# A change to a kernel

A Trainium2 kernel in raw Bass. Each change is traced through the code before it is run; then its result is given, and at the end why.

## The inputs

From the reference program:

~~~python
kernel_name = 'mk_prb_d1_jaxref_r8_db2e30'
~~~

The reference program's inputs, by name, type and shape:

~~~text
L0_attn_x: float32 [32, 256, 128]
L0_attn_ln1_g: float32 [128]
L0_attn_ln1_b: float32 [128]
L0_attn_ln2_g: float32 [128]
L0_attn_ln2_b: float32 [128]
L0_attn_rms_in_w: float32 [128]
L0_attn_Wq: float32 [128, 128]
L0_attn_Wk: float32 [128, 128]
L0_attn_Wv: float32 [128, 256]
L0_attn_conv_q_w: float32 [128, 4]
L0_attn_conv_k_w: float32 [128, 4]
L0_attn_conv_v_w: float32 [256, 4]
L0_attn_Wa: float32 [128, 4]
L0_attn_dt_bias: float32 [4]
L0_attn_A_log: float32 [4]
L0_attn_Wb: float32 [128, 4]
L0_attn_Wg: float32 [128, 256]
L0_attn_o_norm_w: float32 [64]
L0_attn_Wo: float32 [256, 128]
L0_attn_W2: float32 [128, 128]
L0_attn_b2: float32 [128]
L0_ffn_shared_up: float32 [2, 64, 128]
L0_ffn_shared_down: float32 [2, 128, 64]
L0_ffn_routed_up: float32 [16, 64, 128]
L0_ffn_routed_down: float32 [16, 128, 64]
L0_ffn_router_w: float32 [16, 128]
~~~

## The kernel

This version passes the check below. Parts that the changes do not touch are left out, as marked.

~~~python
from contextlib import ExitStack
import concourse.bass as bass
from concourse import mybir
F32 = mybir.dt.float32
BF16 = mybir.dt.bfloat16
ALU = mybir.AluOpType
ACT = mybir.ActivationFunctionType
AX = mybir.AxisListType
P = 128
T = 256
SEQ = 4
N = SEQ * T
TILES = N // P
HALF = 512
C = 32
NC_SEQ = T // C
NCH = N // C
# ... lines 18 to 25 left out
LN_EPS = 1e-5
EPS = 1e-6
G_LEAST = -200.0
C_IDENT, C_MEAN, C_HEAD, C_HEADQ, C_LATER, C_UPTO, C_BEFORE = 0, 128, 256, 384, 512, 640, 672
C_COLS = C_BEFORE + C
W_Q, W_K, W_V, W_G, W_AB = 0, 128, 256, 512, 768
W_COLS = W_AB + 2 * H
(V_LN1G, V_LN1B, V_LN2G, V_LN2B, V_RMS, V_ON0, V_ON1, V_B2, V_CONV) = (0, 1, 2, 3, 4, 5, 6, 7, 8)
V_COLS = V_CONV + 4 * TAPS
HB = C // 2
STEPS = [(hf, m) for hf in range(2) for m in range(BLKS)]
NSTEPS = len(STEPS)
# ... lines 38 to 44 stand in the diff
def _jobs(groups):
    dense, mixed = [], []
    def features(g):
        dense.extend((name, g, hf) for name in ("xnT", "xsT") for hf in range(2))
    def steps(r, places):
        mixed.extend(("up", *step_at(r, i, groups)) for i in places if step_at(r, i, groups))
    def post(p, *names):
        mixed.extend((name, p, hf) for name in names for hf in range(2))
    features(0)
    for r in range(groups + 1):
        if r >= 2:
            post(r - 2, "w2")
        steps(r, (0,))
        if r >= 2:
            post(r - 2, "final")
        steps(r, range(1, NSTEPS))
        if r >= 1:
            post(r - 1, "enc", "h2T")
        if r == groups:
            post(r - 1, "w2", "final")
# ... lines 65 to 72 stand in the diff
        if r + 1 < groups:
            features(r + 1)
        dense += [("ogate", r, b, hf) for b in range(2) for hf in range(2)] + [("mergeX", r), ("mergeZ", r)]
    return dense, mixed
BANKS_A, BANKS_U = (0, 1, 2), (3, 4)
BANK_Y, BANK_CHAIN, BANK_O = 5, 6, 7
def build(nc, x, consts, sel_in, wproj_in, wup_in, wdown_in, wo_in, w2_in, router_in, vecs_in, rowb_in,
          out, scr_a, scr_t):
    groups = x.shape[0] // N
    ctx = ExitStack()
    with ctx:
        def sb(name, shape, dt=F32):
# ... lines 85 to 89 left out
            def at(self, g, k):
                return g * self.per + (self.first + k)
        def chunks(ap):
            return ap.rearrange("p (c i) -> p c i", i=C)
# ... lines 94 to 113 left out
        xin = sb("xin", [P, TILES, P])
# ... lines 115 to 121 left out
        conv = sb("conv", [P, 4, N])
        brow = sb("brow", [P, NCH, C])
        decay = sb("decay", [P, NCH, C])
        fromst = sb("fromst", [P, NCH, C])
# ... lines 126 to 154 left out
        gateT = sb("gateT", [P, P])
# ... lines 156 to 159 left out
        kg = sb("kg", [P, NCH, C])
        qg = sb("qg", [P, NCH, C])
        kend = sb("kend", [P, NCH, C])
# ... lines 163 to 182 left out
        pmask, am, lane_t = chunks(pmask), chunks(am), chunks(lane_t)
        xin_flat = xin[:, :, :].rearrange("p t d -> p (t d)")
        xs, at, gcol = tiles(xin_flat), chunks(xin_flat), chunks(rl[:, 0, :])
        mcum = chunks(hT[:, :])
        gb = rl[:, :, :].rearrange("p k (t h r) -> p k t h r", h=H, r=C)
        ttb0 = chunks(rl[:, 1, :])
        lane_a = chunks(rl[:, 0, :])
        rl_flat = rl[:, :, :].rearrange("p k n -> p (k n)")
        def diagonal(flat, at_):
            two = flat[:, at_:at_ + 2 * (HB * C + HB)].rearrange("p (b r) -> p b r", b=2)
            return two[:, :, 0:HB * C].rearrange("p b (l i) -> p b l i", i=C)
        diag_a, diag_t = diagonal(rl_flat, 0), diagonal(raw_, 3 * N)
        at_turned, inv_turned = chunks(raw_[:, N:2 * N]), chunks(raw_[:, 2 * N:3 * N])
        merge_x = raw_[:, 3 * N:3 * N + NCH * HB].rearrange("p (c i) -> p c i", i=HB)
        kcol, bcol = chunks(sq[:, 0, :]), chunks(sq[:, 1, :])
        wproj_raw = conv[:, 0, 0:W_COLS]
        wo_raw = tiles(conv[:, 2, 0:2 * P])
# ... lines 200 to 210 left out
        dense, mixed = _jobs(groups)
        bank_at = {job: (BANKS_A[n % 3], n // 3) for n, job in enumerate(dense)}
# ... lines 213 to 227 left out
        xn_ready = Signal("xn_ready", 1)
# ... lines 229 to 245 left out
        kq_ready = Signal("kq_ready", 2)
        mcum_ready = Signal("mcum_ready", 1)
        mask_ready = Signal("masked_decay_ready", 2)
        at_ready = Signal("at_ready", 4)
# ... lines 250 to 257 left out
        scaled_ready = Signal("scaled_kq_ready", 3)
        kcol_ready = Signal("kcol_ready", 1)
# ... lines 260 to 267 left out
        o_full = Signal("o_full", NC_SEQ)
# ... lines 269 to 292 left out
        def copied(g, name, *rest):
            b, n = bank_at[(name, g, *rest)]
            return free[b].sem, n + 2
# ... lines 296 to 299 left out
        def bc_last(ap, n):
            return ap.unsqueeze(len(ap.shape)).broadcast_to([*ap.shape, n])
# ... lines 302 to 310 left out
        def step(r, i):
            return step_at(r, i, groups)
        def hid_at(p, n):
            return (p * NSTEPS + n) % DEPTH
        last_p = groups - 1
        block = ctx.enter_context(nc.Block())
        @block.sync
        def _(sp):
# ... lines 319 to 341 left out
            def store(p):
                sp.wait_ge(*copied(p, "final", 1))
                sp.dma_start(out[p * N:(p + 1) * N, :].rearrange("(t p) d -> p t d", p=P), xx2) \
                    .then_inc(y_stored.sem, 16)
            def load_next(g):
                sp.wait_ge(*copied(g, "xsT", 1))
# ... lines 348 to 353 left out
            def store_gate(g):
                sp.wait_ge(*copied(g, "gateT"))
                sp.dma_start(gate_scr[g % 2].rearrange("t e n -> (t e) n"), gateT[:]).then_inc(gate_stored.sem, 16)
# ... lines 357 to 369 left out
            def load_behind(r, i):
                if step(r, i) and step(r, i)[1] in ROUTED:
                    q, n = step(r, i)
                    q, at_ = divmod(q * len(ROUTED) + gated(n) - 1 + DEPTH, len(ROUTED))
                    if q < groups:
                        load_gate(q, at_)
            def round_(r):
                p, g = r - 1, r
                if g < groups:
                    load_again(g)
                if g + 1 < groups:
                    load_next(g)
# ... lines 382 to 388 stand in the diff
                                load_gate(0, at_)
                    if i == 10 and g < groups:
                        relayout(g)
                    if i == 16 and g < groups:
                        relayout_back(g)
                    load_behind(r, i)
            load(0)
            for r in range(groups + 1):
                round_(r)
            store(last_p)
            sp.wait_ge(y_stored.sem, 16 * groups + 1)
        @block.gpsimd
        def _(pool):
# ... lines 402 to 404 left out
            def front(g, link):
                pool.wait_ge(stats1.sem, stats1.at(g, 1))
                link(rsqrt_into(rstd[:, :], mv[:, :, 1], lnw[:, 0, :], K_LNEPS, link))
                link(pool.tensor_tensor(lnw[:, 1, :], mv[:, :, 1], rstd[:, :], ALU.mult))
                link(pool.tensor_tensor(lnw[:, 2, :], lnw[:, 1, :], rstd[:, :], ALU.mult))
                rsqrt_into(rs2[:, :], lnw[:, 2, :], lnw[:, 3, :], K_LNEPS, link).then_inc(rstd1_ready.sem, 1)
            def masks(g, link):
                pool.wait_ge(conv_ready.sem, conv_ready.at(g, 2))
                pool.wait_ge(*copied(g, "decay", 1))
                pool.tensor_tensor(pmask, decay[:], bc_mid(cst[:, C_UPTO:C_UPTO + C], NCH), ALU.mult) \
                    .then_inc(mask_ready.sem, 1)
                pool.wait_ge(*copied(g, "brow", 1))
# ... lines 417 to 432 stand in the diff
                    .then_inc(orr_ready.sem, 1)
            def out_gate(p, c):
                pool.wait_ge(oT_ready.sem, oT_ready.at(p, c + 1))
                for v2 in range(2):
                    ins = pool.tensor_tensor(bchunk(og, v2, c), bchunk(og, v2, c), bchunk(ogate, v2, c), ALU.mult)
                ins.then_inc(og_ready.sem, 1)
            def tail(p, link):
                pool.wait_ge(stats2.sem, stats2.at(p, 1))
                rsqrt_into(rstd2[:, :], mv2[:, :, 1], lnw2[:, :], K_LNEPS, link).then_inc(rstd2_ready.sem, 1)
            def sums(p):
                pool.wait_ge(y_evac.sem, y_evac.at(p, 2))
                pool.tensor_tensor(xx2, x2, xres_[p % 2][:], ALU.add).then_inc(xx2_ready.sem, 1)
            def norm_scales(g):
                n = [0]
                def link(ins):
                    n[0] += 1
                    ins.then_inc(pool_n.sem, 1)
                    pool.wait_ge(pool_n.sem, pool_n.at(g, n[0]))
                front(g, link)
                assert n[0] == pool_n.per, n
            def round_(r):
                p, g, after = (q if 0 <= q < groups else None for q in (r - 1, r, r + 1))
                chain = {"a": 0, "b": 0}
                def link_a(ins):
                    chain["a"] += 1
                    ins.then_inc(pool_a.sem, 1)
                    pool.wait_ge(pool_a.sem, pool_a.at(g, chain["a"]))
                def link_b(ins):
                    chain["b"] += 1
# ... lines 462 to 481 stand in the diff
                if g is not None:
                    assert chain["a"] == pool_a.per, chain
                if p is not None:
                    assert chain["b"] == pool_b.per, chain
            norm_scales(0)
            for r in range(groups + 1):
                round_(r)
        @block.scalar
        def _(act):
            act.wait_ge(loaded.sem, 144)
            act.wait_ge(cst_ready.sem, 1)
            act.activation(exp_a[:], rowb[:, 2 * H:3 * H], ACT.Exp).then_inc(cst_ready.sem, 1)
            def project(g, b4):
                for hf in range(2):
# ... lines 496 to 499 left out
                    act.activation(half(conv[:, b4, :], hf), bank(g, "qkv", b4, hf), ACT.Copy, scale=w) \
                        .then_inc(emptied(g, "qkv", b4, hf), 1)
            def exp_of(g, name, dst):
                for hf in range(2):
                    act.wait_ge(*full_of(g, name, hf))
                    act.activation(dst[:, 16 * hf:16 * hf + 16, :], chunks(bank(g, name, hf)), ACT.Exp) \
                        .then_inc(emptied(g, name, hf), 1)
            def normalise_again(g):
# ... lines 508 to 510 left out
                act.wait_ge(xn_ready.sem, xn_ready.at(g, 1))
                for t in range(TILES):
                    ins = act.activation(xs[:, t, :], xn_[g % 3][:, t, :], ACT.Copy, scale=rs2[:, t:t + 1])
                ins.then_inc(xs_ready.sem, 1)
            def features(g):
# ... lines 516 to 519 left out
                for hf in range(2):
                    act.wait_ge(*full_of(g, "xsT", hf))
                    act.activation(half(hT, hf), bank(g, "xsT", hf), ACT.Identity,
                                   scale=vecs[:, V_LN1G:V_LN1G + 1], bias=vecs[:, V_LN1B:V_LN1B + 1]) \
                        .then_inc(emptied(g, "xsT", hf), 1)
            def feature_squares(g):
                if g:
                    act.wait_ge(scaled_ready.sem, scaled_ready.at(g - 1, 3))
                for hf in range(2):
                    act.wait_ge(*copied(g, "xsT", hf))
                    act.activation(half(sq[:, 0, :], hf), half(hT, hf), ACT.Square).then_inc(hsq_ready.sem, 1)
            def rms(g):
# ... lines 532 to 536 left out
                act.wait_ge(*copied(g, "rms", 0))
                act.wait_ge(*copied(g, "rms", 1))
                act.activation(rl[:, 0, :], rl[:, 0, :], ACT.Exp, scale=-0.5).then_inc(rms_ready.sem, 1)
            def small_exps(g, link):
                act.preload_act_table_set("natural_log_exp_and_others")
                act.wait_ge(*copied(g, "router"))
                act.activation(er[:], lsh[:], ACT.Exp).then_inc(er_ready.sem, 1)
                act.wait_ge(*copied(g, "ab"))
                link(act.activation(zabs[:], zab[:], ACT.Abs))
                act.activation(zexp[:], zabs[:], ACT.Exp, scale=-1.0).then_inc(zexp_ready.sem, 1)
                act.wait_ge(zexp_ready.sem, zexp_ready.at(g, 1))
                act.activation(zln[:], zexp[:, :, 0:H], ACT.Ln, bias=k_(K_ONE)).then_inc(zexp_ready.sem, 1)
            def silu(g, b4):
                act.wait_ge(conv_ready.sem, conv_ready.at(g, b4 + 1))
                act.activation(conv[:, b4, :], conv[:, b4, :], ACT.Silu).then_inc(act_ready.sem, 1)
            def squares(g, b2):
                act.wait_ge(act_ready.sem, act_ready.at(g, b2 + 1))
                act.activation(sq[:, b2, :], conv[:, b2, :], ACT.Square).then_inc(sq_ready.sem, 1)
            def slot(g, c, link):
                if c == 0:
                    rms(g)
                if c == 1:
                    small_exps(g, link)
                    project(g, 0)
                if c == 2:
                    project(g, 1)
                    for hf in range(2):
# ... lines 564 to 576 stand in the diff
                if c == 4:
                    project(g, 2)
                    norms(g)
                    project(g, 3)
                if c == 5:
                    silu(g, 2)
                    silu(g, 3)
            def norms(g):
                act.preload_act_table_set("natural_log_exp_and_others")
                for b2 in range(2):
                    for hf in range(2):
                        act.wait_ge(*full_of(g, "l2", b2, hf))
                        act.activation(half(rl[:, b2, :], hf), bank(g, "l2", b2, hf), ACT.Ln,
                                       bias=k_(K_EPSQ if b2 == 0 else K_EPS)).then_inc(emptied(g, "l2", b2, hf), 1)
                    act.wait_ge(*copied(g, "l2", b2, 0))
                    act.wait_ge(*copied(g, "l2", b2, 1))
                    act.activation(rl[:, b2, :], rl[:, b2, :], ACT.Exp, scale=-0.5).then_inc(rl2_ready.sem, 1)
            def keep_pt(p, g):
                act.wait_ge(*copied(g, "pairs", 3))
                if p is not None:
                    act.wait_ge(o_full.sem, o_full.at(p, NC_SEQ))
                act.activation(pt[:], pmask, ACT.Copy).then_inc(pt_ready.sem, 1)
            def merge(g):
                act.wait_ge(*full_of(g, "mergeX"))
                act.activation(merge_x, bank(g, "mergeX").rearrange("p (c i) -> p c i", i=HB), ACT.Copy) \
# ... lines 602 to 619 left out
            def o_copy(p, c):
                act.wait_ge(o_full.sem, o_full.at(p, c + 1))
                act.activation(bseq(o, c), by_seq(BANK_O), ACT.Copy).then_inc(o_ready.sem, 1)
            def o_squares(p, c):
                act.wait_ge(o_ready.sem, o_ready.at(p, c + 1))
                act.activation(bseq(on, c), bseq(o, c), ACT.Square, scale=VD ** -0.5).then_inc(osq_ready.sem, 1)
            def norm2(p):
                for hf in range(2):
                    act.wait_ge(*full_of(p, "h2T", hf))
                    act.activation(half(h2T, hf), bank(p, "h2T", hf), ACT.Identity,
                                   scale=vecs[:, V_LN2G:V_LN2G + 1], bias=vecs[:, V_LN2B:V_LN2B + 1]) \
# ... lines 631 to 636 left out
            def round_(r):
                p, g, after = (q if 0 <= q < groups else None for q in (r - 1, r, r + 1))
# ... lines 639 to 643 left out
                for c in range(NC_SEQ):
# ... lines 645 to 651 left out
                    if g is not None:
                        slot(g, c, link)
# ... lines 654 to 659 left out
                    if c == 7 and after is not None:
                        normalise_again(after)
                gelu(r, 15)
                if after is not None:
                    features(after)
# ... lines 665 to 669 left out
                if after is not None:
                    feature_squares(after)
# ... lines 672 to 681 left out
            for r in range(groups + 1):
                round_(r)
        @block.vector
        def _(dve):
# ... lines 686 to 692 left out
            dve.tensor_scalar(wproj[:], wproj_raw, vecs[:, V_RMS:V_RMS + 1], None, ALU.mult)
            dve.tensor_scalar(wo[:, 0, :], wo_raw[:, 0, :], vecs[:, V_ON0:V_ON0 + 1], None, ALU.mult)
            dve.tensor_scalar(wo[:, 1, :], wo_raw[:, 1, :], vecs[:, V_ON1:V_ON1 + 1], None, ALU.mult)
            dve.tensor_copy(ident_b[:], ident).then_inc(cst_ready.sem, 1)
            dve.wait_ge(cst_ready.sem, 3)
            dve.tensor_scalar(neg_a[:], exp_a[:], -1.0, None, ALU.mult).then_inc(cst_ready.sem, 1)
            dve.wait_ge(cst_ready.sem, 4)
            def convolve(g, b4, link):
                dve.wait_ge(*copied(g, "qkv", b4, 0))
                dve.wait_ge(*copied(g, "qkv", b4, 1))
                cv = conv[:, b4, :].rearrange("p (s t) -> p s t", t=T)
                for i in range(PAD):
                    w = vecs[:, V_CONV + TAPS * b4 + i:V_CONV + TAPS * b4 + i + 1]
                    ins = dve.scalar_tensor_tensor(out=cv, in0=raw[:, b4, :, i:i + T], scalar=w, in1=cv,
                                                   op0=ALU.mult, op1=ALU.add)
# ... lines 708 to 710 left out
            def select_experts(g, link):
                dve.wait_ge(er_ready.sem, er_ready.at(g, 1))
                link(dve.tensor_reduce(esum[:], er[:], AX.X, ALU.add))
                dve.reciprocal(erec[:], esum[:])
                for t in range(TILES):
                    last = dve.max(top8[:, t, :], er[:, t, :])
                link(last)
                thr = top8[:, :, TOPK - 1:TOPK].broadcast_to([P, TILES, E])
                dve.tensor_tensor(gt[:], er[:], thr, ALU.is_gt)
                link(dve.tensor_tensor(cum[:, 0, :, 8:], er[:], thr, ALU.is_equal))
                dve.tensor_reduce(ngt[:], gt[:], AX.X, ALU.add)
                at_ = 0
                for s, to in ((1, 1), (2, 2), (4, 1), (8, 2)):
                    link(dve.tensor_tensor(cum[:, to, :, 8:], cum[:, at_, :, 8:], cum[:, at_, :, 8 - s:8 + E - s],
                                           ALU.add))
                    at_ = to
                link(dve.tensor_tensor(cnt[:], cum[:, at_, :, 8:], bc_last(ngt[:, :], E), ALU.add))
                link(dve.scalar_tensor_tensor(out=keep[:], in0=cnt[:], scalar=float(TOPK), in1=cum[:, 0, :, 8:],
                                              op0=ALU.is_le, op1=ALU.mult))
                link(dve.tensor_tensor(keep2[:], keep[:], gt[:], ALU.add))
                link(dve.tensor_tensor(gun[:], keep2[:], er[:], ALU.mult))
                dve.tensor_tensor(gfull[:], gun[:], bc_last(erec[:, :], E), ALU.mult).then_inc(gate_ready.sem, 1)
            def decay_and_beta(g, link):
# ... lines 734 to 740 left out
                link(dve.tensor_tensor(zg[:], zsp[:], bc_mid(neg_a[:, :], TILES), ALU.mult))
                link(dve.tensor_tensor(zbeta[:], znum[:], zrec[:], ALU.mult))
                dve.tensor_copy(gb[:, 1], bc_last(zbeta[:, :, :], C))
                dve.tensor_scalar(gb[:, 0], bc_last(zg[:, :, :], C), G_LEAST, None, ALU.max) \
# ... lines 745 to 755 left out
            def normalise(g):
                dve.wait_ge(rstd1_ready.sem, rstd1_ready.at(g, 1))
                dve.wait_ge(stats1.sem, stats1.at(g, 1))
                for t in range(TILES):
                    last = dve.tensor_scalar(xn_[g % 3][:, t, :], xin[:, t, :], mv[:, t, 0:1], rstd[:, t:t + 1],
                                             ALU.subtract, ALU.mult)
                last.then_inc(xn_ready.sem, 1)
            def turn_inverse(g):
                dve.wait_ge(tt_loaded.sem, tt_loaded.at(g, 64))
                dve.transpose(inv_turned, ttb0).then_inc(inv_turned_ready.sem, 1)
            def take_inverse(g, link):
                dve.wait_ge(*full_of(g, "mergeZ"))
                z = bank(g, "mergeZ").rearrange("p (c i) -> p c i", i=HB)
                ins = dve.tensor_tensor(ttb0[:, :, HB:C], ttb0[:, :, HB:C], z, ALU.subtract)
# ... lines 770 to 776 stand in the diff
                    dve.wait_ge(*full_of(g, "router"))
                    link(dve.tensor_reduce(lmax[:], logits, AX.X, ALU.max))
                    dve.tensor_tensor(lsh[:], logits, bc_last(lmax[:, :], E), ALU.subtract) \
                        .then_inc(emptied(g, "router"), 1)
                    dve.wait_ge(rms_ready.sem, rms_ready.at(g, 1))
                    dve.wait_ge(*copied(g, "xsT", 1))
                    dve.tensor_tensor(hn[:], hT[:], rl[:, 0, :], ALU.mult).then_inc(hn_ready.sem, 1)
                if c == 1:
                    dve.wait_ge(*full_of(g, "ab"))
                    dve.tensor_tensor(zab[:], bank(g, "ab")[:, 0:TILES * 2 * H].rearrange("p (t n) -> p t n", n=2 * H),
                                      bc_mid(rowb[:, 0:2 * H], TILES), ALU.add).then_inc(emptied(g, "ab"), 1)
                if c == 2:
                    convolve(g, 0, link)
                    for hf in range(2):
                        dve.wait_ge(*full_of(g, "grow", hf))
                        dve.transpose(gcol[:, 16 * hf:16 * hf + 16, :], chunks(bank(g, "grow", hf))) \
                            .then_inc(emptied(g, "grow", hf), 1)
                    dve.wait_ge(*copied(g, "grow", 0))
                    dve.wait_ge(*copied(g, "grow", 1))
                    dve.tensor_tensor(mcum, gcol, bc_mid(cst[:, C_UPTO:C_UPTO + C], NCH), ALU.mult) \
                        .then_inc(mcum_ready.sem, 1)
                if c == 3:
                    convolve(g, 1, link)
                if c == 4:
                    convolve(g, 2, link)
# ... lines 802 to 807 stand in the diff
            def invert(g, steps, link):
                if 0 in steps:
                    dve.wait_ge(lane_ready.sem, lane_ready.at(g, 64))
                for j in steps:
                    ins = inverse_step(j, link)
                    if j < HB - 2:
# ... lines 814 to 823 stand in the diff
                    dve.tensor_tensor(conv[:, b2, :], conv[:, b2, :], rl[:, b2, :], ALU.mult) \
                        .then_inc(kq_ready.sem, 1)
                dve.wait_ge(kq_ready.sem, kq_ready.at(g, 2))
                dve.transpose(kcol, chunks(conv[:, 1, :])).then_inc(kcol_ready.sem, 1)
            def pairs(g):
                dve.wait_ge(mask_ready.sem, mask_ready.at(g, 2))
                for q in range(4):
                    dve.wait_ge(*full_of(g, "pairs", q))
                    pr = bank(g, "pairs", q).rearrange("p (c n) -> p c n", n=2 * C)
                    eight = slice(8 * q, 8 * q + 8)
                    dve.tensor_tensor(at[:, eight, :], pr[:, :, C:2 * C], am[:, eight, :], ALU.mult) \
                        .then_inc(at_ready.sem, 1)
                    dve.tensor_tensor(pmask[:, eight, :], pr[:, :, 0:C], pmask[:, eight, :],
                                      ALU.mult).then_inc(emptied(g, "pairs", q), 1)
            def start_inverse(g, link):
# ... lines 839 to 841 left out
                dve.wait_ge(*copied(g, "brow", 1))
                dve.transpose(bcol, brow[:])
                dve.wait_ge(at_ready.sem, at_ready.at(g, 4))
                dve.transpose(at_turned, at).then_inc(at_turned_ready.sem, 1)
            def to_columns(g):
                for v2 in range(2):
                    dve.wait_ge(act_ready.sem, act_ready.at(g, 3 + v2))
                    dve.transpose(vtok[:, :, v2 * 32:v2 * 32 + 32], chunks(conv[:, 2 + v2, :]))
                dve.wait_ge(*copied(g, "fromstart", 1))
                dve.tensor_copy(egend[:], fromst[:, :, C - 1])
            def product(r, i):
                if step(r, i) and step(r, i)[1] in ROUTED:
                    p, n = step(r, i)
                    at_ = gated(n) - 1
                    arrived = gate_loaded[at_ % DEPTH]
                    dve.wait_ge(arrived.sem, arrived.at(p, 32 * (at_ // DEPTH + 1)))
                    dve.wait_ge(*copied(p, "up", n))
                    h = hid[:, hid_at(p, n), :]
                    dve.tensor_tensor(h, h, gates[:, at_ % DEPTH, :], ALU.mult).then_inc(hid_ready.sem, 1)
            def add_ffn(p, hf):
                four = slice(4 * hf, 4 * hf + 4)
                dve.wait_ge(xres_loaded.sem, xres_loaded.at(p, 16))
                dve.wait_ge(down_done.sem, down_done.at(p, (hf + 1) * BLKS))
                xres = xres_[p % 2]
                dve.tensor_tensor(xres[:, four, :], tiles(ps[:, BANK_Y, :]), xres[:, four, :], ALU.add) \
                    .then_inc(y_evac.sem, 1)
            def chunk_first(p, c, link):
# ... lines 869 to 871 left out
                link(dve.tensor_tensor(sdec[:], state[:], bc_last(egend[:, c::NC_SEQ], VD), ALU.mult))
# ... lines 873 to 878 left out
            def out_turn(p, c, link):
                dve.wait_ge(orr_ready.sem, orr_ready.at(p, c + 1))
                link(dve.tensor_tensor(bseq(on, c), bseq(o, c), bc_last(orr[:, c::NC_SEQ], VD), ALU.mult))
# ... lines 882 to 886 left out
            def residual(p, link):
# ... lines 888 to 892 left out
                for hf in range(2):
                    dve.wait_ge(*copied(p, "enc", hf))
# ... lines 895 to 901 left out
            def norm2(p):
                dve.wait_ge(rstd2_ready.sem, rstd2_ready.at(p, 1))
                dve.wait_ge(stats2.sem, stats2.at(p, 1))
                for t in range(TILES):
                    last = dve.tensor_scalar(h2[:, t, :], x2[:, t, :], mv2[:, t, 0:1], rstd2[:, t:t + 1],
                                             ALU.subtract, ALU.mult)
# ... lines 908 to 915 left out
            def inverse_step(j, link):
                left = HB - 1 - j
                m = lane_m[:, 0:2 * (j + 1) * left].rearrange("p (b l i) -> p b l i", b=2, i=left)
                row = diag_a[:, :, j:j + 1, j + 1:HB].broadcast_to([P, 2, j + 1, left])
                col = diag_t[:, :, 0:j + 1, j:j + 1].broadcast_to([P, 2, j + 1, left])
                link(dve.tensor_tensor(m, row, col, ALU.mult))
                return dve.tensor_tensor(diag_t[:, :, 0:j + 1, j + 1:HB], diag_t[:, :, 0:j + 1, j + 1:HB], m,
                                         ALU.subtract)
            def round_(r):
                p, g, after = (q if 0 <= q < groups else None for q in (r - 1, r, r + 1))
                chain = {"a": 0, "b": 0}
                def link_a(ins):
                    chain["a"] += 1
                    ins.then_inc(dve_a.sem, 1)
                    dve.wait_ge(dve_a.sem, dve_a.at(g, chain["a"]))
                def link_b(ins):
                    chain["b"] += 1
                    ins.then_inc(dve_b.sem, 1)
                    dve.wait_ge(dve_b.sem, dve_b.at(p, chain["b"]))
                if p is not None:
                    dve.memset(state[:], 0.0).then_inc(s_ready.sem, 1)
                for c in range(NC_SEQ):
                    if p is not None:
                        chunk_first(p, c, link_b)
                    if c:
# ... lines 941 to 950 stand in the diff
                        if c >= 2:
                            out_turn(p, c - 2, link_b)
                        chunk_last(p, c)
# ... lines 954 to 965 stand in the diff
                    out_mean(p, NC_SEQ - 1)
                    out_turn(p, NC_SEQ - 2, link_b)
                product(r, 15)
                if g is not None:
                    invert(g, range(5, 8), link_a)
                if p is not None:
                    out_turn(p, NC_SEQ - 1, link_b)
# ... lines 973 to 988 stand in the diff
                    output(p)
                if p is not None:
                    assert chain["b"] == dve_b.per, chain
            statistics(0)
            normalise(0)
            for r in range(groups + 1):
                round_(r)
        @block.tensor
        def _(pe):
            pe.wait_ge(loaded.sem, 144)
            pe.wait_ge(cst_ready.sem, 4)
# ... lines 1000 to 1019 left out
            def features(g):
                for name, src, ready in (("xnT", xn_[g % 3], xn_ready), ("xsT", xs, xs_ready)):
# ... lines 1022 to 1024 left out
            def slot(g, c):
                if c == 0:
                    for hf in range(2):
                        pe.wait_ge(hsq_ready.sem, hsq_ready.at(g, hf + 1))
                        one(g, ("rms", hf), cst[:, C_MEAN:C_MEAN + P], half(sq[:, 0, :], hf))
                    pe.wait_ge(*copied(g, "xnT", 0))
                    pe.wait_ge(*copied(g, "xnT", 1))
                    pe.wait_ge(*room(g, "router"))
                    for t in range(TILES):
                        ins = pe.matmul(bank(g, "router")[:, t * E:(t + 1) * E], xnT_[g % 2][:, t * P:(t + 1) * P], wrout[:],
                                        start=True, stop=True)
                    ins.then_inc(filled(g, "router"), 1)
                if c == 1:
                    pe.wait_ge(hn_ready.sem, hn_ready.at(g, 1))
                    pe.wait_ge(*room(g, "ab"))
                    for t in range(TILES):
                        ins = pe.matmul(bank(g, "ab")[:, t * 2 * H:(t + 1) * 2 * H], hn[:, t * P:(t + 1) * P],
                                        wproj[:, W_AB:W_AB + 2 * H], start=True, stop=True)
                    ins.then_inc(filled(g, "ab"), 1)
                    project(g, 0)
                if c == 2:
                    project(g, 1)
                    pe.wait_ge(gb_ready.sem, gb_ready.at(g, 1))
                    for name, kind in (("grow", 0), ("brow", 1)):
# ... lines 1049 to 1061 stand in the diff
                        pe.wait_ge(sq_ready.sem, sq_ready.at(g, b2 + 1))
                        col = (C_HEADQ, C_HEAD)[b2]
                        for hf in range(2):
                            one(g, ("l2", b2, hf), cst[:, col:col + P], half(sq[:, b2, :], hf))
                    project(g, 3)
                if c == 5:
                    pairs(g)
            def pairs(g):
                pe.wait_ge(kq_ready.sem, kq_ready.at(g, 2))
                for q in range(4):
                    pe.wait_ge(*room(g, "pairs", q))
                    hold()
                    for n in range(8):
                        cols = slice((8 * q + n) * C, (8 * q + n + 1) * C)
                        ins = heads(n, bank_at[("pairs", g, q)][0], 2 * C, lambda r: conv[r, 1, cols],
                                    lambda r: conv[r, 0:2, cols], True, True)
                    ins.then_inc(filled(g, "pairs", q), 1)
            def merge(g):
# ... lines 1080 to 1083 left out
                for c in range(NCH):
                    ins = heads(c, bank_at[("mergeX", g)][0], HB, lambda r: at_turned[r, c, :],
                                lambda r: ttb0[r, c, HB:C], True, True)
                ins.then_inc(filled(g, "mergeX"), 1)
            def merge_last(g):
                pe.wait_ge(*copied(g, "mergeX"))
                pe.wait_ge(*room(g, "mergeZ"))
                hold()
                for c in range(NCH):
                    ins = heads(c, bank_at[("mergeZ", g)][0], HB,
                                lambda r: inv_turned[r.start:r.start + HB, c, :],
                                lambda r: merge_x[r.start:r.start + HB, c, :], True, True)
                ins.then_inc(filled(g, "mergeZ"), 1)
            def turn_gate(g):
                pe.wait_ge(gate_ready.sem, gate_ready.at(g, 1))
                pe.wait_ge(*room(g, "gateT"))
                pe.transpose(bank(g, "gateT")[:, 0:P], gfull[:, :, :].rearrange("p t e -> p (t e)"), ident) \
                    .then_inc(filled(g, "gateT"), 1)
# ... lines 1102 to 1106 left out
            def down(r, i):
                if step(r, i):
                    p, n = step(r, i)
                    hf, m = STEPS[n]
                    if m == 0:
                        pe.wait_ge(*copied(p, "up", n))
                        pe.wait_ge(y_evac.sem, y_evac.at(p, hf))
                    else:
                        pe.wait_ge(hid_ready.sem, hid_ready.at(p, gated(n)))
                    h = hid[:, hid_at(p, n), :]
                    for t in range(4):
                        ins = pe.matmul(ps[:, BANK_Y, t * P:(t + 1) * P], h[:, t * P:(t + 1) * P], wdown[:, m, :],
                                        start=(m == 0 and t == 0), stop=(m == BLKS - 1), skip_group_check=True)
                    ins.then_inc(down_done.sem, 1)
# ... lines 1121 to 1126 left out
            def chunk_first(p, c):
                if c == 0:
# ... lines 1129 to 1131 left out
                    pe.wait_ge(scaled_ready.sem, scaled_ready.at(p, 3))
# ... lines 1133 to 1136 left out
                for b in range(SEQ):
                    ins = heads(b, BANK_CHAIN, VD, lambda r: kg[r, b * NC_SEQ + c, :],
# ... lines 1139 to 1143 left out
                for b in range(SEQ):
                    heads(b, BANK_O, VD, lambda r: qg[r, b * NC_SEQ + c, :], lambda r: state[r, b, :],
# ... lines 1146 to 1153 left out
            def chunk_last(p, c):
                pe.wait_ge(d_ready.sem, d_ready.at(p, c + 1))
                hold()
                for b in range(SEQ):
                    ins = heads(b, BANK_CHAIN, VD, lambda r: kend[r, b * NC_SEQ + c, :],
# ... lines 1159 to 1163 left out
                ins.then_inc(o_full.sem, 1)
# ... lines 1165 to 1178 left out
            def project_w2(p):
                for hf in range(2):
                    pe.wait_ge(*copied(p, "h2T", hf))
                    one(p, ("w2", hf), w2[:], half(h2T, hf))
            def turn_out(p):
                for hf in range(2):
                    pe.wait_ge(*copied(p, "w2", hf))
                    turn(p, ("final", hf), [gelT[:, t * P:(t + 1) * P] for t in range(4 * hf, 4 * hf + 4)])
            def round_(r):
                p, g, after = (q if 0 <= q < groups else None for q in (r - 1, r, r + 1))
                for c in range(NC_SEQ):
                    if p is not None:
                        chunk_first(p, c)
                    if c == 0 and p:
                        project_w2(p - 1)
                    up(r, 2 * c)
                    if p is not None:
                        chunk_middle(p, c)
                    if g is not None:
                        slot(g, c)
                    if c >= 6:
                        down(r, 2 * c - 2)
                    if p is not None:
# ... lines 1202 to 1208 stand in the diff
                        down(r, 2 * c - 1)
                if after is not None:
                    features(after)
                up(r, 16)
                down(r, 14)
# ... lines 1214 to 1224 stand in the diff
                    turn_h2(p)
                if g is not None:
                    merge_last(g)
                else:
                    project_w2(p)
                    turn_out(p)
            features(0)
            for r in range(groups + 1):
                round_(r)
def _constants():
    import numpy as np
    cst = np.zeros((P, C_COLS), np.float32)
# ... lines 1237 to 1296 left out
~~~

## The check

Each version is built for the chip and then run in the instruction-level simulator with its race detector on. The run must end, and the outputs must be finite and agree with the reference within bounds. A version can fail by a data race, a semaphore race, a deadlock, NaN or inf, wrong values, a read of memory that it has not written, or a refusal by the build. The simulator fills memory that was never written with NaN and refuses most reads of bytes that still belong to an earlier tile.

## Change 1, to the kernel above

~~~diff
--- before.py
+++ after.py
@@ -38,7 +38,7 @@
 SLOTS = T // C
 DEPTH = 4
 ROUTED = [n for n, (hf, m) in enumerate(STEPS) if m]
-BEHIND = 6
+BEHIND = 8
 def step_at(r, i, groups):
     s = NSTEPS * r + i - BEHIND
     return divmod(s, NSTEPS) if 0 <= s < groups * NSTEPS else None
@@ -65,8 +65,8 @@
             break
         dense += [("rms", r, 0), ("rms", r, 1), ("router", r), ("ab", r)]
         dense += [("qkv", r, b, hf) for b in range(2) for hf in range(2)]
-        dense += [(name, r, hf) for name in ("grow", "brow") for hf in range(2)] + [("gateT", r)]
-        dense += [(name, r, hf) for name in ("decay", "fromstart") for hf in range(2)]
+        dense += [(name, r, hf) for name in ("grow", "brow", "decay", "fromstart") for hf in range(2)]
+        dense += [("gateT", r)]
         dense += [("qkv", r, 2, hf) for hf in range(2)]
         dense += [("l2", r, b, hf) for b in range(2) for hf in range(2)]
         dense += [("qkv", r, 3, hf) for hf in range(2)] + [("pairs", r, q) for q in range(4)]
@@ -382,7 +382,7 @@
                 if p >= 1:
                     store(p - 1)
                 for i in range(NSTEPS):
-                    if i == 2 and g < groups:
+                    if i == 4 and g < groups:
                         store_gate(g)
                         if g == 0:
                             for at_ in range(DEPTH):
@@ -417,16 +417,6 @@
                 link(pool.tensor_tensor(am, decay[:], brow[:], ALU.mult))
                 pool.tensor_tensor(am, am, bc_mid(cst[:, C_BEFORE:C_BEFORE + C], NCH), ALU.mult) \
                     .then_inc(mask_ready.sem, 1)
-            def scale(p, g):
-                if p is not None:
-                    pool.wait_ge(o_full.sem, o_full.at(p, NC_SEQ))
-                pool.wait_ge(*copied(g, "fromstart", 1))
-                pool.wait_ge(kq_ready.sem, kq_ready.at(g, 2))
-                pool.tensor_tensor(kg[:], chunks(conv[:, 1, :]), fromst[:], ALU.mult).then_inc(scaled_ready.sem, 1)
-                pool.tensor_tensor(qg[:], chunks(conv[:, 0, :]), fromst[:], ALU.mult).then_inc(scaled_ready.sem, 1)
-                pool.wait_ge(kcol_ready.sem, kcol_ready.at(g, 1))
-                pool.tensor_tensor(kend[:], kcol, bc_last(decay[:, :, C - 1], C), ALU.mult) \
-                    .then_inc(scaled_ready.sem, 1)
             def out_norm(p, c, link):
                 pool.wait_ge(oms_ready.sem, oms_ready.at(p, c + 1))
                 rsqrt_into(orr[:, c::NC_SEQ], oms[:, c::NC_SEQ], omr[:, c::NC_SEQ], K_EPS, link) \
@@ -462,20 +452,18 @@
                     ins.then_inc(pool_b.sem, 1)
                     pool.wait_ge(pool_b.sem, pool_b.at(p, chain["b"]))
                 for c in range(NC_SEQ):
+                    if after is not None and c == 4:
+                        norm_scales(after)
                     if g is not None and c == 4:
                         masks(g, link_a)
                     if p is not None and c >= 1:
                         out_norm(p, c - 1, link_b)
                     if p is not None and c >= 2:
                         out_gate(p, c - 2)
-                    if after is not None and c == 4:
-                        norm_scales(after)
                 if p is not None:
                     out_norm(p, NC_SEQ - 1, link_b)
                     out_gate(p, NC_SEQ - 2)
                     out_gate(p, NC_SEQ - 1)
-                if g is not None:
-                    scale(p, g)
                 if p is not None:
                     tail(p, link_b)
                     sums(p)
@@ -564,13 +552,13 @@
                         act.wait_ge(*full_of(g, "brow", hf))
                         act.activation(brow[:, 16 * hf:16 * hf + 16, :], chunks(bank(g, "brow", hf)), ACT.Copy) \
                             .then_inc(emptied(g, "brow", hf), 1)
+                if c == 3:
+                    exp_of(g, "decay", decay)
+                    exp_of(g, "fromstart", fromst)
                     act.wait_ge(*full_of(g, "gateT"))
                     if g:
                         act.wait_ge(gate_stored.sem, gate_stored.at(g - 1, 16))
                     act.activation(gateT[:], bank(g, "gateT")[:, 0:P], ACT.Copy).then_inc(emptied(g, "gateT"), 1)
-                if c == 3:
-                    exp_of(g, "decay", decay)
-                    exp_of(g, "fromstart", fromst)
                     for b2 in range(2):
                         silu(g, b2)
                         squares(g, b2)
@@ -770,7 +758,7 @@
                 ins.then_inc(emptied(g, "mergeZ"), 1)
                 dve.wait_ge(*copied(g, "mergeZ"))
                 dve.tensor_tensor(ttb[:], ttb0, bcol, ALU.mult).then_inc(ttb_ready.sem, 1)
-            def slot(p, g, c, link):
+            def slot(p, g, after, c, link):
                 if c == 0:
                     dve.memset(raw[:, :, :, 0:PAD], 0.0)
                     logits = bank(g, "router")[:, 0:TILES * E].rearrange("p (t e) -> p t e", e=E)
@@ -802,6 +790,9 @@
                     scale_pairs(g)
                 if c == 5:
                     convolve(g, 3, link)
+                    if after is not None:
+                        normalise(after)
+                        dve.wait_ge(xn_ready.sem, xn_ready.at(after, 1))
                     pairs(g)
                 if c == 6:
                     start_inverse(g, link)
@@ -814,10 +805,19 @@
                         link(ins)
                     else:
                         ins.then_inc(inv_ready.sem, 1)
-            def choose(g, link):
+            def decays(g, link):
                 dve.wait_ge(*copied(g, "ab"))
                 decay_and_beta(g, link)
-                select_experts(g, link)
+            def scale(p, g):
+                dve.wait_ge(*copied(g, "fromstart", 1))
+                if p is not None:
+                    dve.wait_ge(o_full.sem, o_full.at(p, NC_SEQ))
+                dve.wait_ge(kq_ready.sem, kq_ready.at(g, 2))
+                dve.wait_ge(kcol_ready.sem, kcol_ready.at(g, 1))
+                dve.tensor_tensor(kg[:], chunks(conv[:, 1, :]), fromst[:], ALU.mult).then_inc(scaled_ready.sem, 1)
+                dve.tensor_tensor(kend[:], kcol, bc_last(decay[:, :, C - 1], C), ALU.mult) \
+                    .then_inc(scaled_ready.sem, 1)
+                dve.tensor_tensor(qg[:], chunks(conv[:, 0, :]), fromst[:], ALU.mult).then_inc(scaled_ready.sem, 1)
             def scale_pairs(g):
                 for b2 in range(2):
                     dve.wait_ge(rl2_ready.sem, rl2_ready.at(g, b2 + 1))
@@ -941,10 +941,10 @@
                         product(r, 2 * c - 1)
                     if p is not None and c:
                         out_mean(p, c - 1)
-                    if c == 4 and p is not None:
+                    if c == 5 and p is not None:
                         add_ffn(p, 1)
                     if g is not None:
-                        slot(p, g, c, link_a)
+                        slot(p, g, after, c, link_a)
                         if c == 7:
                             invert(g, range(0, 2), link_a)
                     if p is not None:
@@ -954,12 +954,14 @@
                         if c == 0 and p:
                             output(p - 1)
                     product(r, 2 * c)
+                    if c == 0 and p is not None:
+                        add_ffn(p, 0)
                     if c == 1 and g is not None:
-                        choose(g, link_a)
+                        decays(g, link_a)
+                    if c == 2 and g is not None:
+                        select_experts(g, link_a)
                     if c == 3 and after is not None:
                         statistics(after)
-                    if c == 4 and after is not None:
-                        normalise(after)
                 if g is not None:
                     invert(g, range(2, 5), link_a)
                 if p is not None:
@@ -973,16 +975,16 @@
                 if g is not None:
                     invert(g, range(8, HB - 1), link_a)
                 product(r, 16)
-                product(r, 17)
                 if p is not None:
                     residual(p, link_b)
                 if g is not None:
-                    add_ffn(g, 0)
                     turn_inverse(g)
                     to_columns(g)
+                product(r, 17)
                 if p is not None:
                     norm2(p)
                 if g is not None:
+                    scale(p, g)
                     take_inverse(g, link_a)
                     assert chain["a"] == dve_a.per, chain
                 else:
@@ -1049,13 +1051,13 @@
                         for hf in range(2):
                             turn(g, (name, hf), [gb[:, kind, t].rearrange("p h r -> p (h r)")
                                                  for t in range(4 * hf, 4 * hf + 4)])
-                    turn_gate(g)
                 if c == 3:
                     pe.wait_ge(mcum_ready.sem, mcum_ready.at(g, 1))
                     mc = mcum.rearrange("p c i -> p (c i)")
                     for name, col in (("decay", C_LATER), ("fromstart", C_HEAD)):
                         for hf in range(2):
                             one(g, (name, hf), cst[:, col:col + P], half(mc, hf))
+                    turn_gate(g)
                     project(g, 2)
                 if c == 4:
                     for b2 in range(2):
@@ -1202,7 +1204,9 @@
                         chunk_last(p, c)
                     if c == 0 and p:
                         turn_out(p - 1)
-                    if 1 <= c < 6:
+                    if c == 1:
+                        down(r, -1)
+                    if c < 6:
                         down(r, 2 * c - 2)
                     up(r, 2 * c + 1)
                     if c:
@@ -1214,11 +1218,9 @@
                 up(r, 17)
                 if p is not None:
                     project_out(p)
-                down(r, 15)
                 if g is not None:
                     out_gates(p, g)
-                down(r, 16)
-                down(r, 17)
+                down(r, 15)
                 if g is not None:
                     merge(g)
                 if p is not None:
~~~

### Trace

1. Hunks in order.
- `BEHIND` 6→8 shifts `step_at`, and with it up, gelu, product, down and the gate loads.
- `_jobs` puts `gateT` after `decay` and `fromstart` in the BANKS_A rotation.
- The sync queue runs `store_gate` at i=4.
- Pool loses `scale` (`kg`, `qg`, `kend`) and runs `norm_scales(after)` before `masks`.
- Scalar copies `gateT` after the two exps in c=3.
- Vector moves `normalise(after)` into slot 5 ahead of `pairs`, splits `choose`, gains `scale`, puts `add_ffn(p, 0)` in c=0 and `add_ffn(p, 1)` in c=5, and moves `product(r, 17)` later.
- Tensor moves `turn_gate` to c=3, defers downs 16 and 17 to the next round as i=-2 and -1, and puts down 15 after `out_gates`.

2. Step numbering. `up(r, 17)` is the last up, so NSTEPS=18, BLKS=9, and ROUTED is n=1..8 and 10..17. With s=18r+i-8, i=0 gives (r-1, 10), i=7 gives (r-1, 17), i=8 gives (r, 0) and i=17 gives (r, 9). `step_at(r, -2)` equals `step_at(r-1, 16)`, and -1 matches 17. In round 0 both are negative, hence None. In the last round i=0..7 still run and later ones are None.

3. Is every down issued once and in order? c=0: -2; c=1: -1, 0, 1; c=2: 2, 3; up to c=5: 8, 9; c=6: 10, 11; c=7: 12, 13; then 14 and 15. All 18 offsets are covered once.

4. Bank Y handover. n=8 is i=-2, issued at c=0. Vector's c=0 ends with `add_ffn(p, 0)`, waiting for `down_done.at(p, 9)`. Down n=9 (i=-1, c=1) waits `y_evac.at(p, 1)`, which that call supplies. n=17 is i=7, issued at c=4. `add_ffn(p, 1)` at c=5 waits for 18 downs, and down i=8 (n=0 of g) at c=5 waits for both evacuations. Does Vector reach c=5 without down 8? It needs products 8 and 9; 8 is unrouted and 9 needs its up, issued at c=4. No cycle, and no accumulation starts over an unread bank.

5. Hidden ring of four. A gelu for i overwrites the slot of down i-4. i=1 needs down 15, which ends the previous round; i=2 needs down -2 at c=0; i=3 needs down -1 at c=1. Up 4 at c=2 needs the bank of gelu 2, so the ring closes. The gelu body and most of its placements are left out. `product(r, 17)` is n=9, not in ROUTED, so moving it changes nothing.

6. Gate loads. The first gate of g is loaded behind n=14 of p, gate index 12, which is i=4. `store_gate(g)` sits at the top of i=4, before `load_behind(r, 4)`. In round 0 the first four loads are at i=4 and the first routed product is i=9. With `relayout` at i=10, gate index 4 (product 13, c=7) was loaded at i=9; index 5 (product 14) is loaded after the relayout, whose data, `at`, comes from `pairs(g)` in Vector's c=5. Product 14 comes after that. `relayout_back` at i=16 needs the end of the inversion, which precedes product 16; that product's index 7 was loaded at i=12. No circle.

7. gateT order. The job list gives grow, brow, decay, fromstart, gateT, qkv 2. Tensor issues the same at c=2 and c=3: the two `one` loops, `turn_gate`, `project(g, 2)`. Scalar drains decay, fromstart, gateT. gateT reuses the bank of the second decay half, already drained. `gate_ready` comes from `select_experts` at the end of Vector's c=2, needing product 4 and Scalar's c=1 exp, neither of which needs Tensor's c=3.

8. Split of `choose`. The `link` calls are counted, not placed: decays in c=1, convolve in c=2, select after. Each wait uses the running count and the total equals the old one. Inside `select_experts` nothing depends on the last unlinked decay operation. Whether its scratch shares bytes with something slot 2 writes lies in declarations left out.

9. xin aliases. `xs` and `at` are views of `xin_flat`. Does `pairs` overwrite xin before normalise has read it? Slot 5 runs `normalise(after)` and waits `xn_ready.at(after, 1)` before `pairs(g)`, so the overwrite is ordered. normalise needs `rstd1_ready` from pool's c=4, where `norm_scales` now comes first. Statistics were issued at Vector's c=3; pool's c=3 needs `out_mean(p, 2)`, also at Vector's c=3. Then masks fill `mask_ready` for `pairs`. No cycle.

10. `scale` on Vector. Operands are SBUF, legal there. It waits for fromstart, `o_full.at(p, NC_SEQ)`, both kq and kcol. The o_full increment follows the `kend` matmul in chunk_last, and matmuls complete in order, so overwriting kg, qg and kend is safe. The decay exps precede the fromstart ones on Scalar, a strict FIFO. Increments are now kg, kend, qg; every printed waiter asks for 3. Removing the pool block leaves its signal with three increments per group.

11. Does the later `scale` create a deadlock? Scalar's `feature_squares(after)` waits `scaled_ready.at(g, 3)`. Vector reaches scale after product 16, `residual(p)`, `turn_inverse`, `to_columns` and `norm2(p)`. The old pool block did not stand behind these. Product 16 needs Scalar's gelu 16; residual waits for enc copies. If either were issued by Scalar behind `feature_squares`, the queues would lock. Lines 665 to 669, between features and feature_squares, are left out and have room for gelu 16, while the enc evacuation is in left-out lines too. Tensor's order (features, up 16) suggests gelu 16 precedes. Nothing printed closes the cycle.

12. Other parties behind scale. `norm2` needs `rstd2_ready` from pool's tail, which now has no scale in front. `take_inverse` needs Scalar's mergeX copy, possibly behind feature_squares, but take_inverse follows scale, so that direction is free. The bcol reader is also after scale and untouched by it. kcol sits in `sq[:, 0]`, and the Square that overwrites it waits for count 3, which includes kend.

13. Tail of Tensor. Down 15 needs product 15, ahead of residual on Vector; project_out and out_gates before it do not visibly need down 15. xres for p is still resident at c=0 of round p+1, since the other group uses the other parity; `sums(p)` waits for both evacuations.

14. Weighing. Printed counts, bank orders and alias waits agree. The riskiest new access is the overwrite of `xin` by `pairs` after the moved normalise, closed by `dve.wait_ge(xn_ready.sem, xn_ready.at(after, 1))`. The residual risk is the Scalar wait on the delayed scale, a deadlock if left-out lines order it badly. The forecast is a pass.

Verdict before the run: it passes the check (chance of passing: 75 in 100).

### Result

The version passed the check. It also gave the right result on a Trainium2 chip.

## Why change 1 passed

A near version failed with a data race:

~~~text
RaceCondition: Single-core race (core 0)
WRITE(xin) without proper synchronization with prior op READ(xin) which is DVE instruction #116, but this WRITE is only synchronized with DVE instructions through #114.
Prior Instruction I-3298 : DVE TensorScalarPtr wait:S[stats1_ready]>=2 out=[dt.float32@xn1_set:[[1024, 128], [1, 128]]] in=[dt.float32@xin_set:[[1024, 128], [1, 128]], dt.float32@mv_set:[[16, 128], [1, 1]], dt.float32@rstd_set:[[8, 128], [1, 1]]] op0=AluOpType.subtract reverse0=False op1=AluOpType.mult reverse1=False apply_transpose=False is_tensor_scalar_addr=False is_scalar_tensor_tensor=False is_tensor_tensor_scan=False negate_second_output=False 
[cut]
~~~

From that version to this one:

~~~diff
--- before.py
+++ after.py
@@ -383,5 +383,5 @@
                     store(p - 1)
                 for i in range(NSTEPS):
-                    if i == 5 and g < groups:
+                    if i == 4 and g < groups:
                         store_gate(g)
                         if g == 0:
@@ -793,4 +793,5 @@
                     if after is not None:
                         normalise(after)
+                        dve.wait_ge(xn_ready.sem, xn_ready.at(after, 1))
                     pairs(g)
                 if c == 6:
@@ -941,5 +942,5 @@
                     if p is not None and c:
                         out_mean(p, c - 1)
-                    if c == 4 and p is not None:
+                    if c == 5 and p is not None:
                         add_ffn(p, 1)
                     if g is not None:
@@ -954,4 +955,6 @@
                             output(p - 1)
                     product(r, 2 * c)
+                    if c == 0 and p is not None:
+                        add_ffn(p, 0)
                     if c == 1 and g is not None:
                         decays(g, link_a)
@@ -971,7 +974,5 @@
                     out_turn(p, NC_SEQ - 1, link_b)
                 if g is not None:
-                    invert(g, range(8, 11), link_a)
-                    add_ffn(g, 0)
-                    invert(g, range(11, HB - 1), link_a)
+                    invert(g, range(8, HB - 1), link_a)
                 product(r, 16)
                 if p is not None:
@@ -1204,8 +1205,11 @@
                     if c == 0 and p:
                         turn_out(p - 1)
+                    if c == 1:
+                        down(r, -1)
                     if c < 6:
                         down(r, 2 * c - 2)
                     up(r, 2 * c + 1)
-                    down(r, 2 * c - 1)
+                    if c:
+                        down(r, 2 * c - 1)
                 if after is not None:
                     features(after)
~~~

The easiest place to break is slot 5. `at` is a view of `xin`: `normalise(after)` reads `xin`, then `pairs(g)` writes `at`. `pairs(g)` already stood in slot 5 after `convolve(g, 3, link)`; this change moves `normalise(after)` in between them. The line that orders them is `dve.wait_ge(xn_ready.sem, xn_ready.at(after, 1))`, since `last.then_inc(xn_ready.sem, 1)` fires on the last of the eight reads.

The near version lacks only that wait there. Its message names a `WRITE(xin)` against DVE instruction #116, a TensorScalarPtr reading `xin_set` with subtract and mult and writing `xn1_set`: a read in `normalise`. The write was synchronised with DVE only through #114. It does not print the writer; the first `at` product of `pairs` is likely.

In the starting kernel `normalise(after)` ended c=4, and `convolve(g, 3, link)` stood between it and `pairs`; its linked waits likely supplied the order, though part of that function is left out.

The deciding rule comes from the message: the checker wants a wait that covers the read, or an explicit drain, between a Vector read and a later Vector write of the same bytes. The Trainium skill's VectorE page shows program order failing for read-after-write, and does not measure this write-after-read. Harm on a chip without the wait is not run.

The moved `scale(p, g)` is safe for its readers: it waits for `o_full`, and the printed consumers wait for count 3.

The trace in hindsight. The forecast was right. Step 9 decided it: it found the `xin` alias and closed it with the same line the near version lacks, and step 14 named it as the riskiest access. It did not say that the starting kernel had `convolve(g, 3, link)` between the two calls. Step 11 rested on left-out Scalar lines; the pass settles that `feature_squares(after)` does not lock against the later `scale` in the run sizes tested. Step 5 left the gelu body open, step 8 the scratch declarations, and step 10 used a partly left-out `chunk_last`; the checker found no fault in these.

To carry over. When a Vector read of a buffer is moved past linked operations to just before a Vector write of an alias of it, check that a semaphore wait covering the last read, or an explicit drain, still stands between them, because this race detector does not accept Vector's queue order for such a pair.
